# A change to a kernel

A Trainium2 kernel in raw Bass. Each change is traced through the code before it is run; then its result is given, and at the end why.

## The inputs

From the reference program:

~~~python
kernel_name = 'mk_vit_tower_d2_tok_img768_r4_dcd939'
~~~

The reference program's inputs, by name, type and shape:

~~~text
x: float32 [8, 3, 128, 128]
L0_tok_W: float32 [192, 768]
L0_tok_b: float32 [192]
L0_attn_w_inp: float32 [1, 192, 576]
L0_attn_b_inp: float32 [576]
L0_attn_w_out: float32 [1, 192, 192]
L0_attn_b_out: float32 [192]
L0_attn_omega: float32 [16, 16]
L0_ffn_Wg: float32 [192, 4]
L0_ffn_bg: float32 [4]
L0_ffn_Wge: float32 [4, 192, 8]
L0_ffn_bge: float32 [4, 8]
L0_ffn_W1: float32 [32, 192, 768]
L0_ffn_b1: float32 [32, 768]
L0_ffn_W2: float32 [32, 768, 192]
L0_ffn_b2: float32 [32, 192]
L1_attn_Wq: float32 [192, 192]
L1_attn_bq: float32 [192]
L1_attn_Wk: float32 [192, 192]
L1_attn_bk: float32 [192]
L1_attn_Wv: float32 [192, 192]
L1_attn_bv: float32 [192]
L1_attn_Wo: float32 [192, 192]
L1_attn_bo: float32 [192]
L1_ffn_gate_weight: float32 [8, 192]
L1_ffn_gate_bias: float32 [8]
L1_ffn_w1: float32 [8, 128, 192]
L1_ffn_w2: float32 [8, 192, 128]
L1_ffn_w3: float32 [8, 128, 192]
L1_ffn_sw1: float32 [128, 192]
L1_ffn_sw2: float32 [192, 128]
L1_ffn_sw3: float32 [128, 192]
~~~

## The kernel

This version passes the check below. Parts that the changes do not touch are left out, as marked.

~~~python
import math
from contextlib import ExitStack, nullcontext
import numpy as np
import concourse.bass as bass
from concourse import mybir
F32 = mybir.dt.float32
I32 = mybir.dt.int32
U32 = mybir.dt.uint32
F16 = mybir.dt.float16
ALU = mybir.AluOpType
ACT = mybir.ActivationFunctionType
X = mybir.AxisListType.X
P = 128
NIMG, NCH, IMG, PATCH = 8, 3, 128, 16
SIDE = IMG // PATCH
SEQ = SIDE * SIDE
TOK = NIMG * SEQ
NT = TOK // P
IPT = P // SEQ
D = 192
# ... lines 21 to 23 left out
H, HD = 12, 16
HPAD = 32
# ... lines 26 to 31 left out
G, EG = 4, 8
NE = G * EG
HID = 768
KH = HID // P
PICKS = 4
NOV = (TOK * PICKS) // P - 1
XW = D + DB
RING = 4
STEPS = 8
ROUNDS = NE // STEPS
OV_ROUNDS = -(-NOV // STEPS)
# ... lines 43 to 57 left out
def shape_constants():
    c = np.zeros((P, NCONST), np.float32)
    def put(name, a):
        c[:, CONST[name][0]:CONST[name][1]] = a
    row = np.arange(P)
    pos = row % SEQ
    put("ident", np.eye(P))
    put("causal", np.arange(SEQ)[None, :] >= pos[:, None])
    put("future", -BIG * (np.arange(SEQ)[None, :] > pos[:, None]))
    half = D // 2
    freq = (1.0 / (np.float32(10000.0) ** (np.arange(half, dtype=np.float32) * np.float32(2.0) / np.float32(D)))).astype(np.float32)
    ang = pos.astype(np.float32)[:, None] * freq[None, :]
    put("rope_cos", np.repeat(np.cos(ang), 2, axis=1))
    put("rope_sin", np.stack([-np.sin(ang), np.sin(ang)], axis=2).reshape(P, D))
    put("before", row[:, None] < row[None, :])
    put("earlier", EG - np.arange(EG)[None, :])
    put("place", 1 + np.arange(P)[None, :])
    put("ones", 1.0)
# ... lines 76 to 82 stand in the diff
    put("rfm_eps", RFM_EPS)
    return c
def columns(w, twice=False):
    out = np.zeros((P, 2, w.shape[1]), np.float32)
# ... lines 87 to 90 left out
def rows_of(v):
    return np.broadcast_to(v[None, :], (P, v.shape[0]))
def by_parity(v):
    return np.repeat(v.reshape(NPAIR, 2, HD).transpose(1, 0, 2).reshape(2, D // 2), SEQ, axis=0)
def packed(*parts):
    return np.ascontiguousarray(np.concatenate([np.asarray(a, np.float32).reshape(a.shape[0], -1) for a in parts], axis=1))
# ... lines 97 to 127 left out
def vit_tower(nc, dram, consts, out, dbg=None):
    es = ExitStack()
    with es:
        def sb(name, shape, dt=F32):
            return es.enter_context(nc.sbuf_tensor(name, shape, dt))
        def sem(name):
            return es.enter_context(nc.semaphore(name))
        xn_rows = nc.dram_tensor("xn_rows", (TOK, XW), F32).ap()
        y_picks = nc.dram_tensor("y_picks", (PICKS * TOK, D), F32).ap()
# ... lines 137 to 145 left out
        def views(tile, *shapes):
            out, at = [], 0
            for shape in shapes:
                n = math.prod(shape)
                v = tile[:, at:at + n]
                out.append(v.rearrange("p (a b) -> p a b", a=shape[0]) if len(shape) == 2 else v)
                at += n
# ... lines 153 to 159 left out
        wqkT0, wv0, wo0 = views(attn0_w, (3, D + 1), (2, D), (2, D))
        wqkv1, wo1, bqk1, bv1, bo1 = views(attn1_in, (2, 3 * D), (2, D), (2 * D,), (D // 2,), (D,))
        wroute, broute, b1T, gate_wT, gate_b = views(route_in, (2, G + NE), (G + NE,), (KH, NE + OVPAD), (2, E1), (E1,))
        b1_rows, b2_rows = expert_rows[:, 0:HID], expert_rows[:, HID:HID + D]
# ... lines 164 to 169 stand in the diff
        mv = sb("mv", [P, NT, 2])
        rstd = sb("rstd", [P, NT, 1])
        xn = sb("xn", [P, NT, XW])
        xnT = sb("xnT", [P, 2, TOK])
        qk_pad = sb("qk_pad", [P, NT, 2 * H, HPAD])
        qk_padT = sb("qk_padT", [P, NT, 2 * HB, P])
        foff = sb("foff", [P, NT, 2 * H])
        fmax = sb("fmax", [P, NT, 1])
        fexp = sb("fexp", [P, NT, 2 * H, HD])
        turned = sb("turned", [P, NT, 2 * D])
# ... lines 180 to 185 stand in the diff
        att = sb("att", [P, NT, XW])
        attT = sb("attT", [P, NT, 2, P])
        ggl, gel = sb("ggl", [P, NT, G]), sb("gel", [P, NT * G, EG])
        work_g, work_e = sb("work_g", [P, NT, G]), sb("work_e", [P, NT * G, EG])
# ... lines 190 to 194 left out
        gates = sb("gates", [P, 2, NT * (1 + G)])
        gate_sum = sb("gate_sum", [P, NT * (1 + G)])
        group_gate = sb("group_gate", [P, 2, NT, G])
        comb = sb("comb", [P, NT, NE])
        combT = sb("combT", [NE, TOK])
# ... lines 200 to 211 left out
        pick_g, pick_e = sb("pick_g", [P, 2, NT, G]), sb("pick_e", [P, 2, NT, NE])
        pick_gates = sb("pick_gates", [P, PICKS, NT, G])
        pick_w = sb("pick_w", [P, PICKS * NT])
# ... lines 215 to 223 left out
        y_back = qk_padT[:, :, :, :].rearrange("p t j n -> p t (j n)").rearrange("p t (k d) -> p t k d", k=PICKS)
        score, biased = sb("score", [P, NT, E1]), sb("biased", [P, NT, E1])
        group_sum, shut = sb("group_sum", [P, NT, G]), sb("shut", [P, NT, G])
        chosen_1 = [pick_e[:, r, 0, :].rearrange("p (t e) -> p t e", t=NT) for r in range(2)]
        score_sum, cw = sb("score_sum", [P, NT]), sb("cw", [P, NT, E1])
        rope_swap = after_probs.rearrange("p (t n) -> p t n", t=NT)
        silu = after_probs[:, 0:2 * TOK].rearrange("p (b n) -> p b n", b=2)
        gated = after_probs[:, 2 * TOK:4 * TOK].rearrange("p (b n) -> p b n", b=2)
        ps = es.enter_context(nc.psum_tensor("ps", [P, 8, BANK], F32))
        x_in_dma = [sem(f"x_in_dma{t}") for t in range(NT)]
# ... lines 234 to 239 stand in the diff
        omega_step, omega_sb = sem("omega_step"), sem("omega_sb")
        w_feat_mm, w_feat_sb = sem("w_feat_mm"), sem("w_feat_sb")
        v_mm, v_sb = sem("v_mm"), sem("v_sb")
        qk_mm, feat_centred, qk_pad_ready = sem("qk_mm"), sem("feat_centred"), sem("qk_pad_ready")
        rope_sum = sem("rope_sum")
        qk_padT_mm, qk_padT_sb = sem("qk_padT_mm"), sem("qk_padT_sb")
        scores_mm, scores_read, centred, probs_exp = sem("scores_mm"), sem("scores_read"), sem("centred"), sem("probs_exp")
        probsT_mm, probsT_sb = sem("probsT_mm"), sem("probsT_sb")
        att_mm, att_ready, attT_mm, attT_sb, proj_mm = sem("att_mm"), sem("att_ready"), sem("attT_mm"), sem("attT_sb"), sem("proj_mm")
        route_dma, xn_dma = sem("route_dma"), sem("xn_dma")
        logits_mm, chosen_ready, counts_mm, count_col_mm = sem("logits_mm"), sem("chosen_ready"), sem("counts_mm"), sem("count_col_mm")
        tables_ready, onehot_ready, ids_mm, ids_sb = sem("tables_ready"), sem("onehot_ready"), sem("ids_mm"), sem("ids_sb")
        pool_may = sem("pool_may")
        gates_centred, gates_exp, comb_ready = sem("gates_centred"), sem("gates_exp"), sem("comb_ready")
# ... lines 254 to 260 stand in the diff
        y_back_dma = [sem(f"y_back_dma{t}") for t in range(NT)]
        ffn_dma = sem("ffn_dma")
        qk_biased, rope_cos_part = sem("qk_biased"), sem("rope_cos_part")
        gate_mm, score_ready = sem("gate_mm"), sem("score_ready")
        up1_mm, silu_done, gated_ready, down1_mm, summed = sem("up1_mm"), sem("silu_done"), sem("gated_ready"), sem("down1_mm"), sem("summed")
        dve_step = sem("dve_step")
        out_dma = sem("out_dma")
        ident = const("ident")
        def number_of_ov_tiles(engine):
            engine.wait_ge(tile_info_ready, TILE_INFO)
            return engine.value_load(ov_tiles[0:1, 0:1], min_val=0, max_val=NOV)
        def where_tile(engine, tiles, ov_round, step):
            if ov_round is None or (isinstance(ov_round, int) and ov_round * STEPS + step < 0):
                return nullcontext()
            return engine.If(tiles > ov_round * STEPS + step)
        def is_overflow(ov_round, step):
            return ov_round is not None and not (isinstance(ov_round, int) and ov_round * STEPS + step < 0)
        def expert_of(engine, i, ov_round, step):
            if not is_overflow(ov_round, step):
                return i * STEPS + step
            return engine.value_load(tile_expert[0:1, bass.ds(ov_round * STEPS + step, 1)], min_val=0, max_val=NE - 1)
        def rounds(engine, body):
            body(0, None, True, None)
            with engine.Fori(1, ROUNDS - 1) as i:
# ... lines 285 to 294 stand in the diff
        def _(sp):
            for t in range(NT):
                sp.dma_start(patchesT[:, t].rearrange("p k n -> p (k n)"), dram["patches"][:, t * KP * P:(t + 1) * KP * P]).then_inc(x_in_dma[t], 16)
            sp.dma_start(attn0_rows[:, :], dram["attn0_rows"]).then_inc(attn0_rows_dma, 16)
            sp.dma_start(attn0_w[:, :], dram["attn0_w"]).then_inc(attn0_dma, 16)
            sp.dma_start(attn1_in[:, :], dram["attn1_in"]).then_inc(attn1_dma, 16)
            sp.dma_start(route_in[:, :], dram["route_in"]).then_inc(route_dma, 16)
            sp.dma_start(expert_rows[:, :], dram["expert_rows"]).then_inc(route_dma, 16)
            def load_expert(e, u, done):
                sp.dma_start(expert_w[:, u, :], dram["experts"][bass.ds(e, 1), :, :].rearrange("a p n -> (a p) n")).then_inc(done, 16)
            for u in range(RING):
                load_expert(u, u, w_dma[u])
            sp.dma_start(ffn1[:, :], dram["ffn1_in"]).then_inc(ffn_dma, 16)
            sp.wait_ge(xn_ready, 2 * NT)
            sp.dma_start(xn_rows.rearrange("(t p) d -> p t d", p=P), xn[:, :, :]).then_inc(xn_dma, 16)
            def feed(i, ov_round, first, tiles):
                for u in range(STEPS):
                    with where_tile(sp, tiles, ov_round, u):
                        with where_tile(sp, tiles, ov_round, u + RING):
                            sp.wait_ge(down_mm, i * STEPS + u + 1)
                            load_expert(expert_of(sp, i, ov_round, u + RING), u % RING, w_dma[u % RING])
# ... lines 316 to 324 stand in the diff
        @block.gpsimd
        def _(pool):
            pool.memset(qk_pad[:, :, :, HD:HPAD], 0.0).then_inc(pads_zeroed, 1)
# ... lines 328 to 338 left out
            pool.tensor_copy(row_codes[:, :, :, 0], const("token").unsqueeze(2).to_broadcast([P, NT, NE])).then_inc(tables_ready, 1)
            pool.wait_ge(attn0_rows_dma, 16)
            for a in range(2):
# ... lines 342 to 346 left out
                for t in range(NT):
                    pool.wait_ge(h_ready, h_round * NT + t + 1)
                    pool.tensor_tensor(hb[:, t], h[:, t], bo[a][:, :], ALU.add).then_inc(hb_ready, 1)
                if a == 0:
                    def gather(i, u, first=False):
# ... lines 352 to 356 left out
                        pool.indirect_dma_start(out=x_rows[:, x_u, :], out_offset=None, in_=xn_rows,
                                                in_offset=bass.IndirectOffsetOnAxis(ap=row_ids[:, u % STEPS, 0:1], axis=0),
                                                bounds_check=TOK - 1, oob_is_err=False).then_inc(x_dma[x_u], 16)
                    def send(i, ov_round, first, tiles):
                        for u in range(STEPS):
                            with where_tile(pool, tiles, ov_round, u):
                                with where_tile(pool, tiles, ov_round, u + IDS_AHEAD):
                                    gather(i, u + IDS_AHEAD)
                                pool.wait_ge(y_ready, i * STEPS + u + 1)
                                pool.sem_inc(pool_may, 1)
                                pool.indirect_dma_start(out=y_picks, out_offset=bass.IndirectOffsetOnAxis(ap=row_ids[:, u, 1:2], axis=0),
                                                        in_=y_rows[:, u % RING, :], in_offset=None,
                                                        bounds_check=PICKS * TOK - 1, oob_is_err=False).then_inc(y_dma[u % RING], 16)
# ... lines 370 to 374 left out
                else:
                    for t in range(NT):
                        pool.wait_ge(qk_biased, t + 1)
                        pool.tensor_tensor(fexp[:, t].rearrange("p h f -> p (h f)").rearrange("p (m n) -> p m n", m=2),
                                           turned[:, t].rearrange("p (m n) -> p m n", m=2),
                                           const("rope_cos").unsqueeze(1).to_broadcast([P, 2, D]), ALU.mult).then_inc(rope_cos_part, 1)
        @block.scalar
        def _(act):
# ... lines 383 to 385 left out
            def turned_tokens(r):
                act.wait_ge(moments, (r + 1) * NT)
                act.activation(rstd[:, :, 0], mv[:, :, 1], ACT.Sqrt, bias=const("ln_eps")).then_inc(deviation, 1)
                for t in range(NT):
                    act.wait_ge(xnT_mm, r * NT + t + 1)
                    act.copy(xnT[:, :, t * P:(t + 1) * P], ps[:, TOKENS_BANK[r > 0][t], 0:2 * P].rearrange("p (c n) -> p c n", c=2)).then_inc(xnT_sb, 1)
            act.wait_ge(w_feat_mm, 1)
            for c, rows in ((0, slice(0, P)), (1, slice(0, DB + 1))):
                w = ps[rows, 4 + c, 0:3 * (P + P // HD)].rearrange("p (b n) -> p b n", b=3)
                act.copy(w_feat[rows, c, 0:2 * D].rearrange("p (b n) -> p b n", b=3), w[:, :, 0:P]).then_inc(w_feat_sb, 1)
                act.copy(w_feat[rows, c, 2 * D:].rearrange("p (b n) -> p b n", b=3), w[:, :, P:]).then_inc(w_feat_sb, 1)
# ... lines 397 to 400 left out
            def features_turned(t):
                act.wait_ge(qk_padT_mm, t + 1)
                bank = TURN_BANK[0][t]
# ... lines 404 to 412 left out
            def attention_out(a):
                for t in range(NT):
                    act.wait_ge(attT_mm, NT * a + t + 1)
                    act.copy(attT[:, t], ps[:, 2 * t + 1, 0:2 * P].rearrange("p (c n) -> p c n", c=2)).then_inc(attT_sb, 1)
# ... lines 417 to 427 left out
            def attention(a):
                for t in range(NT):
                    act.wait_ge(qk_padT_mm, NT * a + t + 1)
                    bank = TURN_BANK[a][t]
                    act.copy(qk_padT[:, t].rearrange("p (b j) n -> p b (j n)", b=2), ps[:, bank:bank + 2, 0:HB * P]).then_inc(qk_padT_sb, 1)
                for t in range(NT):
                    act.wait_ge(centred, t + 1)
                    act.activation(probs[:, t].rearrange("p h k -> p (h k)"), probs[:, t].rearrange("p h k -> p (h k)"),
                                   ACT.Exp, scale=float(HD) ** -0.5).then_inc(probs_exp, 1)
                for t in range(NT):
                    act.wait_ge(probsT_mm, t + 1)
                    act.copy(probsT[:, t].rearrange("p (b j) n -> p b (j n)", b=2), ps[:, 2 * t:2 * t + 2, 0:NPAIR // 2 * P]).then_inc(probsT_sb, 1)
# ... lines 440 to 443 left out
            act.activation(gates[:, 1, :], gates[:, 1, :], ACT.Exp).then_inc(gates_exp, 1)
            def gelus(i, ov_round, first, tiles):
                for u in range(STEPS):
                    tile = i * STEPS + u
                    if first and u == 1:
                        act.wait_ge(ov_mm, 1)
                        act.copy(b1T[:, :, NE:NE + NOV], ps[:, 7, 256:256 + KH * NOV].rearrange("p (c e) -> p c e", c=KH)).then_inc(b1T_sb, 1)
# ... lines 451 to 463 stand in the diff
            act.wait_ge(gate_mm, 1)
            act.activation(score[:, :, :].rearrange("p (t b) e -> p b t e", b=2), ps[:, 4:8:2, 0:NT // 2 * E1].rearrange("p b (t e) -> p b t e", e=E1),
                           ACT.Sigmoid).then_inc(score_ready, 1)
            def silus(n, u, first=False):
                act.wait_ge(up1_mm, n + 1)
                if not first:
# ... lines 470 to 473 left out
            silus(2, 0)
            with act.Fori(1, N1 // 2) as i:
                silus(2 * i + 1, 1)
# ... lines 477 to 482 stand in the diff
                for k in range(KP):
                    last = nc.tensor.matmul(ps[:, t, 0:D], patchesT[:, t, k, :], wtokT[:, k, :],
                                            start=(k == 0), stop=(k == KP - 1))
# ... lines 486 to 488 left out
            for c, cols in ((0, slice(0, P)), (1, slice(P, D + 1))):
                for b in range(3):
                    last = nc.tensor.matmul(ps[0:cols.stop - cols.start, 4 + c, b * (P + P // HD):(b + 1) * (P + P // HD)],
                                            wqkT0[:, b, cols], omega_bd[:, :], start=True, stop=True)
            last.then_inc(w_feat_mm, 1)
            def turn_tokens(r):
                for t in range(NT):
                    pe.wait_ge(xn_ready, r * NT + t + 1)
                    for c in range(2):
                        last = nc.tensor.transpose(ps[:, TOKENS_BANK[r > 0][t], c * P:(c + 1) * P], xn[:, t, c * P:(c + 1) * P], ident)
# ... lines 499 to 539 left out
            def scores_by_key(t):
                for j in range(HB):
                    for b in range(IPT):
                        for i in range(HG):
                            rows, cols, half = slice(i * HPAD, i * HPAD + HD), slice(b * SEQ, (b + 1) * SEQ), slice(i % 2 * SEQ, (i % 2 + 1) * SEQ)
# ... lines 545 to 547 left out
            def attention_0():
# ... lines 549 to 573 left out
                for t in range(NT):
                    pe.wait_ge(scores_read, t + 1)
                    for b in range(IPT):
                        for g in range(2):
                            for j in range(HB):
                                pair = 2 * j + g
# ... lines 580 to 583 left out
            def attention(a):
                for t in range(NT):
                    pe.wait_ge(qk_pad_ready, NT * a + t + 1)
                    if TURN_BANK[a][t] in TURN_BANK[a][:t]:
                        pe.wait_ge(qk_padT_sb, NT * a + TURN_BANK[a].index(TURN_BANK[a][t]) + 1)
# ... lines 589 to 591 left out
                for t in range(NT):
# ... lines 593 to 599 left out
                    for i in range(HG):
                        for j in range(HB):
                            for b in range(IPT):
                                rows, cols = slice(i * HPAD, i * HPAD + HD), slice(b * SEQ, (b + 1) * SEQ)
# ... lines 604 to 639 left out
            nc.tensor.matmul(seen[:, 0:NT], const("before"), chosen[:, :, :], start=True, stop=False)
# ... lines 641 to 648 left out
            def ids_in(i, step, ov_round=None):
                tile, b = i * STEPS + step, step % 2
# ... lines 651 to 656 left out
                last.then_inc(ids_mm, 1)
            def rows_in(i, u):
                b, x_u = u % 2, u % RING
                pe.wait_ge(x_dma[x_u], 16 * (i * (STEPS // RING) + u // RING + 1))
# ... lines 661 to 667 stand in the diff
                for half in range(2):
# ... lines 669 to 674 stand in the diff
                        last = nc.tensor.matmul(ps[:, 2 + 2 * buf + half, c * P:(c + 1) * P], w1_tail[rows, w_u, c * P:(c + 1) * P],
                                                x_rowsT[rows, buf, 1, :], start=False, stop=True, skip_group_check=True)
                last.then_inc(up_mm, 1)
            def experts(i, ov_round, first, tiles):
# ... lines 679 to 685 stand in the diff
                            rows_in(i, u + 2)
                        if first and u == 0:
                            pe.wait_ge(ov_onehot_ready, 1)
                            for c in range(KH):
                                nc.tensor.matmul(ps[:, 7, 256 + c * NOV:256 + (c + 1) * NOV], b1_rows[:, c * P:(c + 1) * P], ov_onehot[:, :], start=True, stop=True)
                            nc.tensor.matmul(ps[0:1, 7, 384:384 + NOV], const("row", NE), ov_onehot[:, :], start=True, stop=True).then_inc(ov_mm, 1)
                        if first and u == 1:
                            pe.wait_ge(tile_info_ready, TILE_INFO)
                            pe.wait_ge(b1T_sb, 1)
                        pe.wait_ge(gelu_done, i * STEPS + u + 1)
                        if not (first and u < 2):
                            pe.wait_ge(y_ready, i * STEPS + u - 1)
                        for c in range(KH):
                            last = nc.tensor.matmul(ps[:, 6 + u % 2, 0:D], hidden[:, u % 2, c, :], w2[:, u % RING, c, :], start=(c == 0), stop=(c == KH - 1))
                        last.then_inc(down_mm, 1)
# ... lines 701 to 706 left out
            rows_in(0, 1)
            up_in(0, 0)
            pe.wait_ge(extra_col_ready, 1)
# ... lines 710 to 724 stand in the diff
                for t in (pair, pair + 1):
                    pe.wait_ge(xnT_sb, 2 * NT + (NT if t == 3 else t + 1))
                    nc.tensor.matmul(ps[:, t, 0:2 * D], xnT[:, 0, t * P:(t + 1) * P], wqkv1[:, 0, 0:2 * D], start=True, stop=False)
                for t in (pair, pair + 1):
# ... lines 729 to 774 left out
        def _(dve):
            steps = [0]
            def step(ins):
                steps[0] += 1
                ins.then_inc(dve_step, 1)
                return steps[0]
            def after(n):
                dve.wait_ge(dve_step, n)
            def layer_norm(r):
                dve.wait_ge(deviation, r + 1)
                after(step(dve.reciprocal(rstd[:, :, 0], rstd[:, :, 0])))
                for t in range(NT):
                    ins = dve.tensor_scalar(xn[:, t, 0:D], h[:, t], mv[:, t, 0:1], rstd[:, t], ALU.subtract, ALU.mult)
                    if r == 0:
                        ins.then_inc(xn_ready, 1)
                        continue
                    dve.tensor_scalar(xn[:, t, D:XW], h[:, t, DA:D], mv[:, t, 0:1], rstd[:, t], ALU.subtract, ALU.mult).then_inc(xn_ready, 1)
            def token_moments(r, t):
                dve.wait_ge(h_ready, r * NT + t + 1)
                after(step(dve.bn_stats(stats[:, t], h[:, t])))
                dve.bn_aggr(mv[:, t], stats[:, t]).then_inc(moments, 1)
            def values_out(a):
                for g in range(2):
                    dve.wait_ge(v_mm, 2 * a + g + 1)
                    for q in range(2):
                        rows = slice(q * SEQ, (q + 1) * SEQ)
                        dve.tensor_tensor(v_bd[rows, 4 * g:4 * g + 4, :, q * VW:q * VW + HD],
                                          ps[rows, 6 + g, 0:2 * D].rearrange("p (b j d) -> p b j d", b=4, d=HD),
                                          bv1[rows, :].rearrange("p (j d) -> p j d", d=HD).unsqueeze(1).to_broadcast([SEQ, 4, NPAIR, HD]),
                                          ALU.add).then_inc(v_sb, 1)
            def attention(a):
                for t in range(NT):
# ... lines 807 to 809 left out
                    mask = const("future").unsqueeze(1).unsqueeze(1).to_broadcast([P, HG, HB, SEQ])
                    dve.tensor_tensor(dst, src, mask, ALU.add).then_inc(scores_read, 1)
                    dve.wait_ge(scores_read, NT * a + t + 1)
                    after(step(dve.tensor_reduce(rowmax[:, t], probs[:, t], X, ALU.max)))
                    dve.tensor_tensor(probs[:, t], probs[:, t], rowmax[:, t].unsqueeze(2).to_broadcast([P, H, SEQ]), ALU.subtract).then_inc(centred, 1)
                attention_out(a)
            def attention_out(a):
                for t in range(NT):
                    dve.wait_ge(att_mm, NT * a + t + 1)
                    o = ps[:, 2 * t, 0:H * VW].rearrange("p (h c) -> p h c", c=VW)
                    if a == 0:
                        after(step(dve.tensor_scalar(rden[:, t], o[:, :, HD], RFM_EPS * HD, None, ALU.add)))
# ... lines 822 to 824 left out
                    dve.tensor_tensor(att[:, t, 0:D].rearrange("p (h c) -> p h c", c=HD), o[:, :, 0:HD],
                                      rden[:, t].unsqueeze(2).to_broadcast([P, H, HD]), ALU.mult).then_inc(att_ready, 1)
                for t in range(NT):
                    dve.wait_ge(proj_mm, NT * a + t + 1)
# ... lines 829 to 834 stand in the diff
            dve.wait_ge(omega_sb, 1)
            dve.tensor_reduce(omega_bd[:, P:], omega_bd[:, 0:P].rearrange("p (h f) -> p h f", f=HD), X, ALU.add).then_inc(omega_step, 1)
            dve.wait_ge(omega_step, 1)
            dve.tensor_scalar(omega_bd[:, P:], omega_bd[:, P:], 0.5, None, ALU.mult).then_inc(omega_sb, 1)
            for t in range(NT):
                dve.wait_ge(embed_mm, t + 1)
                dve.tensor_tensor(h[:, t], ps[:, t, 0:D], btok, ALU.add).then_inc(h_ready, 1)
                token_moments(0, t)
            layer_norm(0)
            for t in range(NT):
# ... lines 845 to 848 left out
                step(dve.tensor_tensor(foff[:, t, 0:H], foff[:, t, 0:H], half_sum[:, 0:H], ALU.add))
                after(step(dve.tensor_scalar(foff[:, t, H:2 * H], half_sum[:, H:2 * H], fmax[:, t], None, ALU.add)))
                dve.tensor_tensor(turned[:, t].rearrange("p (h f) -> p h f", f=HD), s,
                                  foff[:, t].unsqueeze(2).to_broadcast([P, 2 * H, HD]), ALU.subtract).then_inc(feat_centred, 1)
            for t in range(NT):
                dve.wait_ge(scores_mm, t + 1)
                dve.tensor_tensor(probsT[:, t].rearrange("p (g j) (b q) -> p g (j b) q", g=2, b=IPT),
                                  ps[:, 2 * t:2 * t + 2, 0:HB * IPT * SEQ].rearrange("p g (m q) -> p g m q", q=SEQ),
                                  const("causal").unsqueeze(1).unsqueeze(1).to_broadcast([P, 2, HB * IPT, SEQ]), ALU.mult).then_inc(scores_read, 1)
# ... lines 858 to 865 left out
            def top2(jobs):
                def each(ins):
                    after([step(ins(*job)) for job in jobs][-1])
                for r in range(2):
# ... lines 870 to 873 left out
                    each(lambda v, hot, work, rest, best, at, n: dve.tensor_tensor(
                        work, work, const("earlier")[:, EG - n:EG].unsqueeze(1).to_broadcast(list(work.shape)), ALU.mult))
                    each(lambda v, hot, work, rest, best, at, n: dve.tensor_reduce(at, work, X, ALU.max))
                    each(lambda v, hot, work, rest, best, at, n: dve.tensor_tensor(
                        hot[r], work, at.unsqueeze(2).to_broadcast(list(work.shape)), ALU.is_equal))
                    if r == 0:
                        each(lambda v, hot, work, rest, best, at, n: dve.scalar_tensor_tensor(
                            out=rest, in0=hot[0], scalar=-BIG, in1=v, op0=ALU.mult, op1=ALU.add))
            def group_job(values):
                return (values, [pick_g[:, r] for r in range(2)], work_g[:, :, :], rest_g[:, :, :],
                        [best[:, r, 0:NT] for r in range(2)], first_of[:, 0:NT], G)
            by_group = "p t (g e) -> p (t g) e"
            hot_e = [pick_e[:, r].rearrange(by_group, g=G) for r in range(2)]
            top2([group_job(ggl[:, :, :]),
                  (gel[:, :, :], hot_e, work_e[:, :, :], rest_e[:, :, :], [best[:, r, NT:] for r in range(2)], first_of[:, NT:], EG)])
            step(dve.tensor_tensor(sel_g[:, :, :], pick_g[:, 0], pick_g[:, 1], ALU.add))
            after(step(dve.tensor_tensor(sel_e[:, :, :], hot_e[0], hot_e[1], ALU.add)))
            def by_expert(x):
                return x.rearrange("p t g -> p (t g)").unsqueeze(2).to_broadcast([P, NT * G, EG])
            dve.tensor_tensor(chosen[:, :, :].rearrange(by_group, g=G), sel_e[:, :, :], by_expert(sel_g[:, :, :]), ALU.mult).then_inc(chosen_ready, 1)
# ... lines 894 to 902 stand in the diff
            after(step(dve.scalar_tensor_tensor(out=home_place[:, :, :], in0=place, scalar=1.0, in1=chosen[:, :, :], op0=ALU.add, op1=ALU.mult)))
            after(codes_done)
            def mark(i, step_, ov_round=None):
                tile, b = i * STEPS + step_, step_ % 2
                if not (isinstance(tile, int) and tile < 2):
                    dve.wait_ge(ids_mm, tile - 1)
                where = place16[:, :].unsqueeze(1).to_broadcast([P, NT, P])
                one = bass.ds(expert_of(dve, i, ov_round, step_), 1)
                if is_overflow(ov_round, step_):
                    ins = dve.scalar_tensor_tensor(out=onehot[:, b], in0=ov_place[:, :, one].to_broadcast([P, NT, P]),
                                                   scalar=const("ov_first")[:, bass.ds(ov_round * STEPS + step_, 1)], in1=where, op0=ALU.subtract, op1=ALU.is_equal)
                else:
                    ins = dve.tensor_tensor(onehot[:, b], home_place[:, :, one].to_broadcast([P, NT, P]), where, ALU.is_equal)
                ins.then_inc(onehot_ready, 1)
            def ids_out(i, step_, first=False):
                tile = i * STEPS + step_
                dve.wait_ge(ids_mm, tile + 1)
                if not (first and step_ < STEPS):
                    dve.wait_ge(y_dma[step_ % RING], 16 * (i * (STEPS // RING) + step_ // RING - 1))
                dve.tensor_tensor(row_ids[:, step_ % STEPS, :], ps[:, step_ % 2, 2 * P:2 * P + 2], const("no_row"), ALU.add).then_inc(ids_sb, 1)
# ... lines 923 to 929 left out
            def extra_tiles(dst, src):
                after(step(dve.tensor_scalar(dst, src, float(P), None, ALU.is_gt)))
                for m in range(2, NT):
                    ins = dve.scalar_tensor_tensor(out=dst, in0=src, scalar=float(m * P), in1=dst, op0=ALU.is_gt, op1=ALU.add)
# ... lines 934 to 948 left out
            step(dve.tensor_tensor(extra_end[:, :], extra_at[:, :], extra_col[:, :], ALU.add))
            after(step(dve.tensor_scalar(ov_from[:, :], const("index", NE), extra_at[:, 0:1], None, ALU.is_ge)))
            dve.scalar_tensor_tensor(out=ov_onehot[:, :], in0=const("index", NE), scalar=extra_end[:, 0:1], in1=ov_from[:, :],
                                     op0=ALU.is_lt, op1=ALU.mult).then_inc(ov_onehot_ready, 1)
            def ov_places():
                after(step(dve.tensor_scalar(ov_shift[:, :], extra_sum[:, 0:NE], float(P), float(P), ALU.mult, ALU.subtract)))
                after(step(dve.tensor_tensor(ov_place[:, :, :], home_place[:, :, :], ov_shift[:, :].unsqueeze(1).to_broadcast([P, NT, NE]), ALU.add)))
                after(step(dve.tensor_tensor(ov_place[:, :, :], ov_place[:, :, :], chosen[:, :, :], ALU.mult)))
            def pick_weights():
                dve.wait_ge(gates_exp, 1)
                after(step(dve.tensor_scalar(gate_sum[:, :], gates[:, 1, :], 1.0, None, ALU.add)))
                after(step(dve.reciprocal(gates[:, 0, :], gate_sum[:, :])))
                after(step(dve.tensor_tensor(gates[:, 1, :], gates[:, 1, :], gates[:, 0, :], ALU.mult)))
                after(step(dve.tensor_tensor(pick_gates[:, :, :, :].rearrange("p (a b) t g -> p a b (t g)", a=2),
                                             pick_g[:, :, :, :].rearrange("p a t g -> p a (t g)").unsqueeze(2).to_broadcast([P, 2, 2, NT * G]),
# ... lines 964 to 970 stand in the diff
                work = [work_e[:, :, :], rest_e[:, :, :]]
                for r in range(2):
                    n = step(dve.tensor_tensor(work[r], hot_e[r], gates[:, r, NT:].unsqueeze(2).to_broadcast([P, NT * G, EG]), ALU.mult))
                after(n)
                step(dve.tensor_tensor(group_gate[:, 0], group_gate[:, 0], group_gate[:, 1], ALU.add))
                after(step(dve.tensor_tensor(work[0], work[0], work[1], ALU.add)))
                dve.tensor_tensor(comb[:, :, :].rearrange(by_group, g=G), work[0], by_expert(group_gate[:, 0]), ALU.mult).then_inc(comb_ready, 1)
            def results(i, ov_round, first, tiles):
                for u in range(STEPS):
                    with where_tile(dve, tiles, ov_round, u):
                        with where_tile(dve, tiles, ov_round, u + HOT_AHEAD):
                            mark(i, u + HOT_AHEAD, ov_round)
                        with where_tile(dve, tiles, ov_round, u + 2):
                            dve.wait_ge(rowsT_mm, i * STEPS + u + 3)
                            with where_tile(dve, tiles, ov_round, u + IDS_AHEAD):
                                ids_out(i, u + IDS_AHEAD, first)
# ... lines 987 to 1018 stand in the diff
                s2 = rope_swap[:, t, 0:2 * D].rearrange("p (m n r) -> p m n r", m=2, r=2)
                sin = const("rope_sin").rearrange("p (n r) -> p n r", r=2)
                dve.wait_ge(qk_biased, t + 1)
                for r in range(2):
                    n = step(dve.tensor_tensor(s2[:, :, :, r], x2[:, :, :, 1 - r], sin[:, :, r].unsqueeze(1).to_broadcast([P, 2, D // 2]), ALU.mult))
                after(n)
                dve.wait_ge(rope_cos_part, t + 1)
                dve.tensor_tensor(qk_pad[:, t, :, 0:HD], fexp[:, t], rope_swap[:, t, 0:2 * D].rearrange("p (h f) -> p h f", f=HD), ALU.add).then_inc(qk_pad_ready, 1)
            for t in range(NT):
                dve.wait_ge(qk_mm, NT + t + 1)
                dve.tensor_tensor(turned[:, t], ps[:, t, 0:2 * D], bqk1[:, :], ALU.add).then_inc(qk_biased, 1)
# ... lines 1030 to 1050 left out
            def gate_product(n, u, first=False):
# ... lines 1052 to 1054 left out
                dve.tensor_tensor(gated[:, u, :], silu[:, u, :], ps[:, 2 * u + 1, :], ALU.mult).then_inc(gated_ready, 1)
            def add_expert(n, u):
                dve.wait_ge(down1_mm, n + 1)
                dve.wait_ge(summed, n)
                for t in range(NT):
                    ins = dve.scalar_tensor_tensor(out=h[:, t], in0=ps[:, 6 - 2 * u + t // 2, (t % 2) * D:(t % 2 + 1) * D],
                                                   scalar=cw[:, t, bass.ds(n - 1, 1)], in1=h[:, t], op0=ALU.mult, op1=ALU.add)
                ins.then_inc(summed, 1)
# ... lines 1063 to 1065 left out
            dve.wait_ge(h_ready, LAST_H * NT)
            for g in range(2):
                hg = h[:, 2 * g:2 * g + 2, :]
                ins = dve.tensor_tensor(hg, ps[:, 6 + g, 0:2 * D].rearrange("p (t d) -> p t d", t=2), hg, ALU.add)
            ins.then_inc(summed, 1)
            gate_product(2, 0)
            add_expert(1, 1)
            with dve.Fori(1, N1 // 2) as i:
                gate_product(2 * i + 1, 1)
                add_expert(2 * i, 0)
                gate_product(2 * i + 2, 0)
# ... lines 1077 to 1082 stand in the diff
LAST_H = 4
def kernel(**inputs):
    import concourse.bacc as bacc
    from concourse.bass_utils import run_bass_kernel_spmd
    nc = bacc.Bacc("TRN2", target_bir_lowering=False, num_devices=1)
    arrays = {f"in_{name}": a for name, a in laid_out({n: np.asarray(v) for n, v in inputs.items()}).items()}
# ... lines 1089 to 1094 left out
~~~

## The check

Each version is built for the chip and then run in the instruction-level simulator with its race detector on. The run must end, and the outputs must be finite and agree with the reference within bounds. A version can fail by a data race, a semaphore race, a deadlock, NaN or inf, wrong values, a read of memory that it has not written, or a refusal by the build. The simulator fills memory that was never written with NaN and refuses most reads of bytes that still belong to an earlier tile.

## Change 1, to the kernel above

~~~diff
--- before.py
+++ after.py
@@ -76,7 +76,7 @@
     put("index", np.arange(NOV)[None, :])
     put("row", row[:, None])
     put("token", row[:, None] + P * np.arange(NT)[None, :] - TOK)
-    put("y_row", row[:, None] + P * np.arange(NT)[None, :] - PICKS * TOK)
+    put("y_row", PICKS * (row[:, None] + P * np.arange(NT)[None, :] - TOK))
     put("no_row", np.array([TOK, PICKS * TOK])[None, :])
     put("ov_first", P * np.arange(OVPAD)[None, :])
     put("ln_eps", LN_EPS)
@@ -164,6 +164,7 @@
         wo, bo = [wo0, wo1], [bo0, bo1]
         omega_bd = sb("omega_bd", [P, P + P // HD])
         w_feat = sb("w_feat", [P, 2, 2 * D + 2 * H])
+        filler = sb("filler", [P, 2 * P])
         h = sb("h", [P, NT, D])
         hb = sb("hb", [P, NT, D])
         stats = sb("stats", [P, NT, 6])
@@ -180,6 +181,7 @@
         probs = sb("probs", [P, NT, H, SEQ])
         probsT = sb("probsT", [P, NT, NPAIR, P])
         patchesT = probsT[:, :, :, :].rearrange("p t j n -> p t (j n)").rearrange("p t (k n) -> p t k n", k=KP)
+        pick_diag = probsT[:, :, :, :].rearrange("p t j n -> p (t j) n")[:, 0:PICKS * NT, :].rearrange("p (k t) n -> p k t n", k=PICKS)
         rowmax = sb("rowmax", [P, NT, H])
         v_bd = sb("v_bd", [P, NIMG, NPAIR, 2 * VW])
         rden = sb("rden", [P, NT, H])
@@ -234,6 +236,7 @@
         wtok_dma, const_dma, attn0_rows_dma, attn0_dma, attn1_dma = sem("wtok_dma"), sem("const_dma"), sem("attn0_rows_dma"), sem("attn0_dma"), sem("attn1_dma")
         pads_zeroed, rows_zeroed = sem("pads_zeroed"), sem("rows_zeroed")
         embed_mm = sem("embed_mm")
+        filler_ready = sem("filler_ready")
         h_ready, hb_ready = sem("h_ready"), sem("hb_ready")
         moments, deviation = sem("moments"), sem("deviation")
         xn_ready, xnT_mm, xnT_sb = sem("xn_ready"), sem("xnT_mm"), sem("xnT_sb")
@@ -254,7 +257,8 @@
         extra_col_ready, extra_at_mm, ov_onehot_ready, ov_mm, tile_info_ready = (
             sem("extra_col_ready"), sem("extra_at_mm"), sem("ov_onehot_ready"), sem("ov_mm"), sem("tile_info_ready"))
         b1T_sb = sem("b1T_sb")
-        combT_mm, combT_sb, b2_mm, b2_added = sem("combT_mm"), sem("combT_sb"), sem("b2_mm"), sem("b2_added")
+        combT_sb = sem("combT_sb")
+        pick_diag_ready, picks_mm = sem("pick_diag_ready"), sem("picks_mm")
         w_dma, x_dma, y_dma = ([sem(f"{n}{u}") for u in range(RING)] for n in ("w_dma", "x_dma", "y_dma"))
         rowsT_mm, rowsT_sb, up_mm, gelu_done, down_mm, y_ready = (
             sem("rowsT_mm"), sem("rowsT_sb"), sem("up_mm"), sem("gelu_done"), sem("down_mm"), sem("y_ready"))
@@ -285,10 +289,11 @@
                 body(i, None, False, None)
             tiles = number_of_ov_tiles(engine)
             body(ROUNDS - 1, -1, False, tiles)
-            with engine.Fori(0, OV_ROUNDS) as r:
-                with engine.If(tiles > r * STEPS):
-                    body(r + ROUNDS, r, False, tiles)
-                engine.nop()
+            with engine.If(tiles > 0):
+                with engine.Fori(0, OV_ROUNDS) as r:
+                    with engine.If(tiles > r * STEPS):
+                        body(r + ROUNDS, r, False, tiles)
+                    engine.nop()
             return tiles
         block = es.enter_context(nc.Block())
         @block.sync
@@ -316,9 +321,9 @@
             tiles = rounds(sp, feed)
             for u in range(RING):
                 sp.wait_ge(y_dma[u], 16 * ((tiles + (NE + RING - 1 - u)) // RING))
-            y_tok = y_picks[0:PICKS * TOK, :].rearrange("(k t p) d -> t p k d", k=PICKS, p=P)
-            for t in range(NT):
-                sp.dma_start(y_back[:, t], y_tok[t]).then_inc(y_back_dma[t], 16)
+            y_tok = y_picks.rearrange("(t p k) d -> t p (k d)", p=P, k=PICKS)
+            for t in range(NT):
+                sp.dma_start(y_back[:, t].rearrange("p k d -> p (k d)"), y_tok[t]).then_inc(y_back_dma[t], 16)
             sp.wait_ge(summed, N1)
             sp.dma_start(out.rearrange("(t i) s d -> (i s) t d", t=NT), h[:, :, :]).then_inc(out_dma, 16)
             sp.wait_ge(out_dma, 16)
@@ -451,13 +456,14 @@
                         act.copy(tile_expert[0:1, 0:NOV], ps[0:1, 7, 384:384 + NOV]).then_inc(tile_info_ready, 1)
                     with where_tile(act, tiles, ov_round, u):
                         act.wait_ge(up_mm, tile + 1)
+                        if first and u in COMB_STEPS:
+                            at = 2 * P * COMB_STEPS.index(u)
+                            act.copy(combT[:, at:at + 2 * P].rearrange("e (b n) -> e b n", b=2), ps[0:NE, 2 + 2 * (u % 2):4 + 2 * (u % 2), 3 * P:4 * P]).then_inc(combT_sb, 1)
                         for c in range(KH):
                             last = act.activation(hidden[:, u % 2, c, :], ps[:, 2 + 2 * (u % 2) + c // 3, (c % 3) * P:(c % 3 + 1) * P], ACT.Gelu,
                                                   bias=b1T[:, c, bass.ds(tile, 1)])
                         last.then_inc(gelu_done, 1)
             rounds(act, gelus)
-            act.wait_ge(combT_mm, 1)
-            act.copy(combT[:, :], ps[0:NE, 0, 0:TOK]).then_inc(combT_sb, 1)
             turned_tokens(2)
             attention(1)
             turned_tokens(3)
@@ -477,6 +483,10 @@
                 silus(2 * i + 2, 0)
         @block.tensor
         def _(pe):
+            def keep_busy(n, bank, cols=2 * P):
+                for _ in range(n):
+                    nc.tensor.matmul(ps[:, bank, 0:cols], filler[:, 0:P], filler[:, 0:cols], start=True, stop=True)
+            pe.wait_ge(filler_ready, 1)
             pe.wait_ge(wtok_dma, 16)
             for t in range(NT):
                 pe.wait_ge(x_in_dma[t], 16)
@@ -661,7 +671,7 @@
                 for c in range(2):
                     last = nc.tensor.transpose(ps[:, b, c * P:(c + 1) * P], x_rows[:, x_u, c * P:(c + 1) * P], ident)
                 last.then_inc(rowsT_mm, 1)
-            def up_in(i, u):
+            def up_in(i, u, first=False):
                 buf, w_u = u % 2, u % RING
                 pe.wait_ge(w_dma[w_u], 16 * (i * (STEPS // RING) + u // RING + 1))
                 pe.wait_ge(rowsT_sb, i * STEPS + u + 1)
@@ -669,6 +679,10 @@
                     for c in range(KH // 2):
                         nc.tensor.matmul(ps[:, 2 + 2 * buf + half, c * P:(c + 1) * P], w1[:, w_u, (c + 3 * half) * P:(c + 3 * half + 1) * P],
                                          x_rowsT[:, buf, 0, :], start=(c == 0), stop=False, skip_group_check=True)
+                if first and u in COMB_STEPS:
+                    pe.wait_ge(comb_ready, 1)
+                    for half in range(2):
+                        nc.tensor.transpose(ps[0:NE, 2 + 2 * buf + half, 3 * P:4 * P], comb[:, 2 * COMB_STEPS.index(u) + half, :], ident)
                 for c in range(KH // 2):
                     for half in range(2):
                         rows = slice(half * DB, (half + 1) * DB)
@@ -679,7 +693,7 @@
                 for u in range(STEPS):
                     with where_tile(pe, tiles, ov_round, u):
                         with where_tile(pe, tiles, ov_round, u + 1):
-                            up_in(i, u + 1)
+                            up_in(i, u + 1, first)
                         with where_tile(pe, tiles, ov_round, u + IDS_AHEAD):
                             ids_in(i, u + IDS_AHEAD, ov_round)
                         with where_tile(pe, tiles, ov_round, u + 2):
@@ -710,15 +724,16 @@
             nc.tensor.matmul(ps[0:NE, 6, 1:2], const("before", NE, NE), extra_col[:, :], start=True, stop=True).then_inc(extra_at_mm, 1)
             tiles = rounds(pe, experts)
             pe.wait_ge(y_ready, tiles + NE)
-            pe.wait_ge(comb_ready, 1)
-            for t in range(NT):
-                last = nc.tensor.transpose(ps[0:NE, 0, t * P:(t + 1) * P], comb[:, t, :], ident)
-            last.then_inc(combT_mm, 1)
-            pe.wait_ge(combT_sb, 1)
-            for t in range(NT):
-                last = nc.tensor.matmul(ps[:, 2 + t // 2, (t % 2) * D:(t % 2 + 1) * D], combT[:, t * P:(t + 1) * P], b2_rows[:, :], start=True, stop=True)
-            last.then_inc(b2_mm, 1)
-            pe.wait_ge(b2_added, 2)
+            pe.wait_ge(combT_sb, 2)
+            for t in range(NT):
+                nc.tensor.matmul(ps[:, 2 * t, 0:D], combT[:, t * P:(t + 1) * P], b2_rows[:, :], start=True, stop=False)
+            keep_busy(4, 7)
+            pe.wait_ge(pick_diag_ready, NT)
+            for t in range(NT):
+                pe.wait_ge(y_back_dma[t], 16)
+                for k in range(PICKS):
+                    last = nc.tensor.matmul(ps[:, 2 * t, 0:D], pick_diag[:, k, t, :], y_back[:, t, k, :], start=False, stop=(k == PICKS - 1))
+                last.then_inc(picks_mm, 1)
             turn_tokens(2)
             pe.wait_ge(attn1_dma, 16)
             for pair in range(0, NT, 2):
@@ -829,6 +844,7 @@
                     dve.wait_ge(hb_ready, NT * a + t + 1)
                     dve.tensor_tensor(h[:, t], ps[:, 2 * t, 0:D], hb[:, t], ALU.add).then_inc(h_ready, 1)
                     token_moments(2 * a + 1, t)
+            dve.memset(filler[:, :], 0.0).then_inc(filler_ready, 1)
             dve.wait_ge(const_dma, 16)
             dve.wait_ge(attn0_rows_dma, 16)
             dve.tensor_scalar(omega_bd[:, 0:P], omega_raw, float(HD) ** -0.25, None, ALU.mult).then_inc(omega_sb, 1)
@@ -894,9 +910,9 @@
             dve.tensor_tensor(gates[:, 1, :], best[:, 1, :], best[:, 0, :], ALU.subtract).then_inc(gates_centred, 1)
             dve.wait_ge(tables_ready, 2)
             codes = row_codes[:, :, :, 1].rearrange(by_group, g=G)
-            after(step(dve.scalar_tensor_tensor(out=work_e[:, :, :].rearrange("p (t g) e -> p t (g e)", t=NT), in0=pick_e[:, 1], scalar=float(TOK),
+            after(step(dve.scalar_tensor_tensor(out=work_e[:, :, :].rearrange("p (t g) e -> p t (g e)", t=NT), in0=pick_e[:, 1], scalar=1.0,
                                                 in1=const("y_row").unsqueeze(2).to_broadcast([P, NT, NE]), op0=ALU.mult, op1=ALU.add)))
-            codes_done = step(dve.scalar_tensor_tensor(out=codes, in0=by_expert(pick_g[:, 1]), scalar=float(2 * TOK), in1=work_e[:, :, :], op0=ALU.mult, op1=ALU.add))
+            codes_done = step(dve.scalar_tensor_tensor(out=codes, in0=by_expert(pick_g[:, 1]), scalar=2.0, in1=work_e[:, :, :], op0=ALU.mult, op1=ALU.add))
             step(dve.memset(extra[:, 0:1], 0.0))
             dve.wait_ge(counts_mm, 1)
             count, place = ps[:, 7, NT * NE:(NT + 1) * NE], ps[:, 7, 0:NT * NE].rearrange("p (t e) -> p t e", t=NT)
@@ -964,7 +980,12 @@
                                              gates[:, :, NT:].unsqueeze(1).to_broadcast([P, 2, 2, NT * G]), ALU.mult)))
                 after(step(dve.tensor_reduce(pick_w[:, :], pick_gates[:, :, :, :].rearrange("p k t g -> p (k t) g"), X, ALU.add)))
                 w = pick_w[:, :].rearrange("p (a b t) -> p a b t", a=2, b=2)
-                step(dve.tensor_tensor(w, w, gates[:, :, 0:NT].unsqueeze(2).to_broadcast([P, 2, 2, NT]), ALU.mult))
+                weighted.append(step(dve.tensor_tensor(w, w, gates[:, :, 0:NT].unsqueeze(2).to_broadcast([P, 2, 2, NT]), ALU.mult)))
+            weighted = []
+            def pick_diagonals(k):
+                after(weighted[0])
+                dve.tensor_tensor(pick_diag[:, k], ident.unsqueeze(1).to_broadcast([P, NT, P]),
+                                  pick_w[:, k * NT:(k + 1) * NT].unsqueeze(2).to_broadcast([P, NT, P]), ALU.mult).then_inc(pick_diag_ready, 1)
             def combine_weights():
                 for r in range(2):
                     step(dve.tensor_tensor(group_gate[:, r], pick_g[:, r], gates[:, r, 0:NT].unsqueeze(2).to_broadcast([P, NT, G]), ALU.mult))
@@ -987,32 +1008,17 @@
                             rows_out(u)
                         if first and u < 3:
                             (pick_weights, combine_weights, ov_places)[u]()
+                        if first and 3 <= u < 3 + PICKS:
+                            pick_diagonals(u - 3)
                         dve.wait_ge(down_mm, i * STEPS + u + 1)
                         if not (first and u < RING):
                             dve.wait_ge(y_dma[u % RING], 16 * (i * (STEPS // RING) + u // RING))
                         dve.tensor_copy(y_rows[:, u % RING, :], ps[:, 6 + u % 2, 0:D]).then_inc(y_ready, 1)
             rounds(dve, results)
-            dve.wait_ge(b2_mm, 1)
-            for g in range(2):
-                dve.tensor_tensor(hb[:, 2 * g:2 * g + 2, :], ps[:, 2 + g, 0:2 * D].rearrange("p (t d) -> p t d", t=2),
-                                  h[:, 2 * g:2 * g + 2, :], ALU.add).then_inc(b2_added, 1)
-            dve.wait_ge(b2_added, 2)
-            after(steps[0])
-            for pair in range(0, NT, 2):
-                dve.wait_ge(y_back_dma[pair], 16)
-                dve.wait_ge(y_back_dma[pair + 1], 16)
-                for k in range(PICKS):
-                    for t in (pair, pair + 1):
-                        ins = dve.scalar_tensor_tensor(out=(h if k == PICKS - 1 else hb)[:, t], in0=y_back[:, t, k],
-                                                       scalar=pick_w[:, k * NT + t:k * NT + t + 1], in1=hb[:, t], op0=ALU.mult, op1=ALU.add)
-                        if k == PICKS - 1:
-                            ins.then_inc(h_ready, 1)
-                        else:
-                            n = step(ins)
-                    if k < PICKS - 1:
-                        after(n)
-                for t in (pair, pair + 1):
-                    token_moments(2, t)
+            for t in range(NT):
+                dve.wait_ge(picks_mm, t + 1)
+                dve.tensor_tensor(h[:, t], ps[:, 2 * t, 0:D], h[:, t], ALU.add).then_inc(h_ready, 1)
+                token_moments(2, t)
             layer_norm(2)
             def rotate(t):
                 x2 = turned[:, t].rearrange("p (m n r) -> p m n r", m=2, r=2)
@@ -1077,6 +1083,7 @@
                 add_expert(2 * i + 1, 1)
             add_expert(N1 - 1, 0)
 TILE_INFO = 2
+COMB_STEPS = (4, 5)
 PADS = 7
 TURN_BANK = ((4, 6, 4, 6), (4, 0, 2, 4))
 TOKENS_BANK = ((4, 5, 6, 7), (1, 3, 5, 7))
~~~

### Trace

1. The hunks in order.
- `y_row` becomes `PICKS * (token - TOK)`.
- `filler` [P, 256] and `pick_diag` are added. The latter is a view of 16 of `probsT`'s 24 blocks.
- Semaphores: `filler_ready`, `pick_diag_ready`, `picks_mm` come in; `combT_mm`, `b2_mm`, `b2_added` go.
- `rounds` gains an outer `If(tiles > 0)`.
- SP reads `y_picks` back as `(t p k) d`.
- ACT copies `combT` in steps 4 and 5 from banks 2,3 and 4,5, columns 384:512.
- PE gets `keep_busy` (bank 7) and the comb transposes inside `up_in`.
- The PE tail accumulates b2 and the picks in banks 0, 2, 4, 6.
- DVE gets the filler memset, multipliers 1.0 and 2.0, `pick_diagonals`, and a short tail that adds PSUM to `h`.

2. Pick numbering. `pick_gates` is viewed as `(a b)`, with `pick_g` broadcast over b, so k = 2a + b. The code is `2.0 * pick_g[:,1] + 1.0 * pick_e[:,1] + y_row`, again 2a + b. `no_row` adds 2048. Token 0, k 0 gives 0; token 511, k 3 gives -4 + 3 + 2048 = 2047; an empty place gives 2048, above `bounds_check` 2047, and is skipped. The readback row 4*(128t + p) + k matches, and 4*192 = 768 = 6*128 fits one t of `qk_padT`. This closes.

3. Outer `If`. With tiles = 0 each inner `If(tiles > r * STEPS)` was already false at r = 0, so all engines skip the same work. With tiles > 0 nothing changes. The value `tiles` is loaded before the branch.

4. Filler. DVE runs `dve.memset(filler...)` before any of its waits, and PE waits `filler_ready` 1, so the bytes are written and no cycle exists. `keep_busy(4, 7)` writes bank 7, columns 0:256. The last bank 7 down product was copied out by DVE, covered by `pe.wait_ge(y_ready, tiles + NE)`; ACT's reads at 256 and 384 were covered by `b1T_sb` and `tile_info_ready`. The next use, `turn_tokens(2)` into bank 7, is by PE as well.

5. `pick_diag`. Does DVE overwrite `probsT` while PE still reads it for layer 0? DVE waited `att_mm` for all four t in `attention_out(0)`, so those reads ended. `weighted` is filled at u = 0 and read at u = 3..6. Four calls make four increments, and PE waits `pick_diag_ready` NT = 4 = PICKS, so all k are present. In layer 1 ACT writes `probsT` after `probsT_mm`, which PE issues after the picks. Whether another buffer of the expert phase aliases `probsT` depends on left-out lines.

6. Could waiting for comb deadlock? PE runs `up_in(0, 4, first)` at u = 3 and waits `comb_ready` 1. DVE runs `combine_weights` at u = 1, before its wait for `down_mm` 2; its needs there are PE work of steps up to 1 and ACT's `gates_exp`, issued before ACT's rounds. No cycle.

7. Places of the transposes. For u = 4, buf 0: `comb` tiles 0 and 1 go to banks 2 and 3, partitions 0:32, columns 384:512. For u = 5, buf 1: tiles 2 and 3 go to banks 4 and 5. The up products use columns 0:384, so no bytes overlap. ACT waits `up_mm`, copies both banks to `combT[:, at:at+256]`, then runs the gelus; PE reuses the pair only after `gelu_done`. Bytes and semaphores close.

8. What of the written bits in those banks? In bank 2 for u = 4, the order on PE is:
- c = 0 with `start=(c == 0)`: bits of the bank cleared, columns 0:128 set.
- c = 1, 2 with `start=False`: clear bits, so overwrite and set columns 128:384.
- `nc.tensor.transpose(ps[0:NE, 2 + 2 * buf + half, 3 * P:4 * P], ...)`.
- tail matmuls with `start=False`, which must add onto columns 0:384.

The Trainium skill's PSUM page says a TensorE write with `first_mm` clears the bits of the whole 2 KiB bank over every 32-partition quadrant it writes, and a later matmul without the flag overwrites where the bit is clear. The transpose writes quadrant 0.

9. Does an fp32 transpose here carry `first_mm`? The call prints no flag. The removed code transposed `comb` into bank 0, columns 0:512, after `rows_in` had transposed `x_rows` into columns 0:256 of that bank. The same page says an fp32 transpose sets bits on its outputs. Without a starting flag, comb tiles 0 and 1 would have been added onto stale rows in partitions 0:32, and the kernel before the change would give wrong weights. In `ids_in`/`rows_in` order, `rows_in` is last on bank 0 in a step, so no later start would have cleared those columns. The call therefore most plausibly starts its own group.

10. Consequence for u = 4. After the transposes, bits of banks 2 and 3 on partitions 0:32 are clear in columns 0:384. The tail matmul for c = 0, half 0 writes all 128 partitions: partitions 32:128 add, while partitions 0:32 overwrite. The product of the first 128 input features is lost there. The same holds for all six hidden chunks, so 6*32 = 192 of 768 hidden units of expert 4's tile hold only the 64-feature tail. u = 5 does the same to expert 5 in banks 4 and 5. Values stay finite. `skip_group_check=True` on the up matmuls switches off the group check on the very groups that are open.

11. Remaining tail. b2 starts groups in banks 0, 2, 4, 6 after `combT_sb` 2; the picks accumulate there with `start=False`, and the only matmuls between are in bank 7, so those bits survive. Each `y_back` read waits `y_back_dma[t]` 16. DVE waits `picks_mm` t+1 and adds to `h`; PE meanwhile works in banks 2(t+1), and transposes for `turn_tokens(2)` go to 1, 3, 5, 7. `h_ready` still gains four increments. No read of the removed `b2_added` or `b2_mm` is printed.

12. Weighing. Ordering, indices and counts close on the printed lines. The one fault is the transpose between the opening and the closing matmuls of the up groups: it clears quadrant 0's bits, and a quarter of the hidden units of two experts' home tiles lose most of their sum. It occurs on every schedule, raises no error, and should show as finite disagreement with the reference. The remaining doubt is that the transpose's flag is inferred, not printed.

Verdict before the run: it gives wrong values (chance of passing: 23 in 100).

### Result

The version passed the check.

## Why change 1 passed

A near version failed with a data race:

~~~text
PsumBankConflict: PSUM bank conflict (core 0): PE WRITE(ps) and the earlier DVE READ(ps) both use PSUM bank 6, partitions 0-31, and nothing orders them: the earlier instruction is DVE instruction #161 and engine PE is only synchronized with DVE instructions through #157.
Prior Instruction I-5734 : DVE TensorCopy wait:S[down_mm]>=3 out=[dt.float32@fexp_set+896:[[1536, 128], [1, 192]]] in=[dt.float32@ps_set+3072:[[4096, 128], [1, 192]]]  update:S[y_ready]++1
[cut]
~~~

From that version to this one (the hunks that bear on the fault; 3 others are left out):

~~~diff
--- before.py
+++ after.py
@@ -457,11 +457,11 @@
                     with where_tile(act, tiles, ov_round, u):
                         act.wait_ge(up_mm, tile + 1)
+                        if first and u in COMB_STEPS:
+                            at = 2 * P * COMB_STEPS.index(u)
+                            act.copy(combT[:, at:at + 2 * P].rearrange("e (b n) -> e b n", b=2), ps[0:NE, 2 + 2 * (u % 2):4 + 2 * (u % 2), 3 * P:4 * P]).then_inc(combT_sb, 1)
                         for c in range(KH):
                             last = act.activation(hidden[:, u % 2, c, :], ps[:, 2 + 2 * (u % 2) + c // 3, (c % 3) * P:(c % 3 + 1) * P], ACT.Gelu,
                                                   bias=b1T[:, c, bass.ds(tile, 1)])
                         last.then_inc(gelu_done, 1)
-                    if first and u == COMB_STEP:
-                        act.wait_ge(combT_mm, 1)
-                        act.copy(combT[:, :].rearrange("e (b n) -> e b n", b=2), ps[0:NE, 6:8, 2 * P:4 * P]).then_inc(combT_sb, 1)
             rounds(act, gelus)
             turned_tokens(2)
@@ -680,4 +680,8 @@
                         nc.tensor.matmul(ps[:, 2 + 2 * buf + half, c * P:(c + 1) * P], w1[:, w_u, (c + 3 * half) * P:(c + 3 * half + 1) * P],
                                          x_rowsT[:, buf, 0, :], start=(c == 0), stop=False, skip_group_check=True)
+                if first and u in COMB_STEPS:
+                    pe.wait_ge(comb_ready, 1)
+                    for half in range(2):
+                        nc.tensor.transpose(ps[0:NE, 2 + 2 * buf + half, 3 * P:4 * P], comb[:, 2 * COMB_STEPS.index(u) + half, :], ident)
                 for c in range(KH // 2):
                     for half in range(2):
@@ -690,5 +694,5 @@
                     with where_tile(pe, tiles, ov_round, u):
                         with where_tile(pe, tiles, ov_round, u + 1):
-                            up_in(i, u + 1)
+                            up_in(i, u + 1, first)
                         with where_tile(pe, tiles, ov_round, u + IDS_AHEAD):
                             ids_in(i, u + IDS_AHEAD, ov_round)
@@ -703,9 +707,4 @@
                             pe.wait_ge(tile_info_ready, TILE_INFO)
                             pe.wait_ge(b1T_sb, 1)
-                        if first and u == COMB_STEP:
-                            pe.wait_ge(comb_ready, 1)
-                            for t in range(NT):
-                                last = nc.tensor.transpose(ps[0:NE, 6 + t // 2, (2 + t % 2) * P:(3 + t % 2) * P], comb[:, t, :], ident)
-                            last.then_inc(combT_mm, 1)
                         pe.wait_ge(gelu_done, i * STEPS + u + 1)
                         if not (first and u < 2):
@@ -1085,5 +1084,5 @@
             add_expert(N1 - 1, 0)
 TILE_INFO = 2
-COMB_STEP = 3
+COMB_STEPS = (4, 5)
 PADS = 7
 TURN_BANK = ((4, 6, 4, 6), (4, 0, 2, 4))
~~~

The easiest place to break is the bank that receives the transposes of `comb`. The near version put them in `ps[0:NE, 6 + t // 2, ...]` at `COMB_STEP = 3`, ahead of `pe.wait_ge(y_ready, i * STEPS + u - 1)`. Bank 6 then still held the down product of step 2. DVE reads it in the TensorCopy with `wait:S[down_mm]>=3`, and PE had waited only for `y_ready` 1 at step 2. The message names that pair: PE WRITE and DVE READ on bank 6, unordered.

Now the transposes go to banks 2 and 3 for u = 4 and banks 4 and 5 for u = 5, columns 384:512, inside `up_in`. `up_in(0, 4)` runs at step 3. Its pair was last read by the gelus of step 2, and PE had already passed `pe.wait_ge(gelu_done, i * STEPS + u + 1)`, value 3. For u = 5 the value is 4. The last tail matmul raises `up_mm` after the transposes, and ACT copies `combT` before the gelus that raise `gelu_done`.

The open up group is a separate question. The pass does not show that the simulator's fp32 transpose leaves the written bits of columns 0:384 alone, since the outputs need agree with the reference only within bounds. No run isolates this, and the chip's behaviour is not run.

The trace in hindsight. Step 12's forecast failed: no disagreement with the reference beyond the bounds showed. Step 9 concluded "The call therefore most plausibly starts its own group" because an accumulating transpose would have spoiled the removed `nc.tensor.transpose(ps[0:NE, 0, t * P:(t + 1) * P], ...)`. That excludes accumulation. Steps 10 and 12 built a loss "on every schedule" on the inference.

The printed call has no `start`, while every neighbouring matmul states one, but that alone does not settle a bank-wide clear. The Trainium skill's never-accumulate, always-clear statement is for 1- and 2-byte transposes; for fp32 it says that the output's own bits were set.

The count of 192 hidden units is right only under that assumption. Step 7 had the real protection, `gelu_done`, but gave it half a sentence without values.

To carry over. When a transpose is moved into a PSUM bank that other engines read, find the wait PE has already passed for that bank's last reader. If the bank holds an open group, treat the transpose's effect on the written bits as unsettled unless a flag or a rule for that element size states it.
